# A change to a kernel

A Trainium2 kernel in raw Bass. Each change is traced through the code before it is run; then its result is given, and at the end why.

## The inputs

From the reference program:

~~~python
kernel_name = 'mk_macaron_d2_jaxref_r8_43f048'
~~~

The reference program's inputs, by name, type and shape:

~~~text
L0_attn_x: float32 [4, 512, 256]
L0_attn_Wq: float32 [256, 256]
L0_attn_bq: float32 [256]
L0_attn_Bq: float32 [16, 256]
L0_attn_Aq: float32 [256, 16]
L0_attn_Wk: float32 [256, 256]
L0_attn_bk: float32 [256]
L0_attn_Bk: float32 [16, 256]
L0_attn_Ak: float32 [256, 16]
L0_attn_Wv: float32 [256, 256]
L0_attn_bv: float32 [256]
L0_attn_Bv: float32 [16, 256]
L0_attn_Av: float32 [256, 16]
L0_attn_Wo: float32 [256, 256]
L0_attn_bo: float32 [256]
L0_attn_Bo: float32 [16, 256]
L0_attn_Ao: float32 [256, 16]
L0_ffn_W_base: float32 [256, 256]
L0_ffn_b_base: float32 [256]
L0_ffn_W_router: float32 [8, 256]
L0_ffn_A_w: float32 [8, 8, 256]
L0_ffn_B_w: float32 [8, 256, 8]
L1_attn_wq_down: float32 [256, 96]
L1_attn_q_norm_w: float32 [96]
L1_attn_wq_up: float32 [96, 2048]
L1_attn_wq_rope: float32 [96, 1024]
L1_attn_wkv_down: float32 [256, 64]
L1_attn_kv_norm_w: float32 [64]
L1_attn_wkv_up: float32 [64, 4096]
L1_attn_wk_rope: float32 [256, 64]
L1_attn_wo: float32 [2048, 256]
L1_ffn_gate_weight: float32 [32, 128, 256]
L1_ffn_up_weight: float32 [32, 128, 256]
L1_ffn_down_weight: float32 [32, 256, 128]
L1_ffn_topk_idx: int32 [2048, 4]
L1_ffn_topk_weight: float32 [2048, 4]
~~~

## The kernel

This version passes the check below. Parts that the changes do not touch are left out, as marked.

~~~python
from contextlib import ExitStack
import numpy as np
import concourse.bass as bass
from concourse import mybir
F32 = mybir.dt.float32
BF16 = mybir.dt.bfloat16
I32 = mybir.dt.int32
U32 = mybir.dt.uint32
ALU = mybir.AluOpType
ACT = mybir.ActivationFunctionType
AX = mybir.AxisListType.X
ds = bass.ds
P = 128
B, L, D = 4, 512, 256
TILES = B * L // P
TPB = L // P
KD = D // P
class Link:
    def __init__(self, eng, sem, tick=None):
        self.eng, self.sem, self.base, self.n, self.tick = eng, sem, 0, 0, tick
    def body(self, base):
        self.base, self.n = base, 0
    def __call__(self, ins):
        self.n += 1
        ins.then_inc(self.sem, 1)
        self.eng.wait_ge(self.sem, self.base + self.n)
        if self.tick is not None:
            stand(self.eng, self.tick)
# ... lines 29 to 37 stand in the diff
def row_scales(dve, link, r):
    for t in range(TILES):
        ins = dve.bn_aggr(r.mv[:, 2 * t:2 * t + 2], r.stats[:, 6 * t:6 * t + 6])
    link(ins)
    var = r.mv[:, :].rearrange("p (j c) -> p j c", c=2)[:, :, 1]
    link(dve.tensor_scalar(r.var[:, :], var, 1e-5, None, ALU.add))
    inverse_root(dve, link, r.var[:, :], r.rstd[:, :], r.tmp[:, :])
def layernorm(dve, r, b, xn, xn_ready):
    normal_rows(dve, r.x, b, r.mv, r.rstd, b * TPB, xn, xn_ready)
# ... lines 47 to 51 left out
class Rows:
    def __init__(self, ctx, nc):
# ... lines 54 to 56 left out
        self.var, self.rstd, self.tmp = sb("x_var", TILES), sb("x_rstd", TILES), sb("x_tmp", TILES)
NE, TOPK, INTER = 32, 4, 128
NC = TILES * TOPK
NBLK = 96
assert NBLK >= B * L * TOPK // P + NE - 1
class Scales:
    def __init__(self, ctx, nc, tag, cols):
        def sb(n, w):
# ... lines 65 to 77 stand in the diff
        dve.tensor_scalar(out[:, j * D:(j + 1) * D], x[:, t * D:(t + 1) * D], mv[:, 2 * (first + j):2 * (first + j) + 1],
                          rstd[:, first + j:first + j + 1], ALU.subtract, ALU.mult).then_inc(ready, 1)
def split3(pool, step, src, rest, hi, mid, lo, done):
    step(pool.tensor_copy(hi, src))
    step(pool.tensor_tensor(rest, src, hi, ALU.subtract))
    step(pool.tensor_copy(mid, rest))
    pool.tensor_tensor(lo, rest, mid, ALU.subtract).then_inc(done, 1)
# ... lines 85 to 87 left out
H, HD, HPG = 16, 16, 4
GROUPS = B * H // HPG
def first_layer(nc, block, sem_of, r, ident, ring, wt, wmain, wlora, iota, bias_qk, bias_v, bias_o, part_dram, slot, rows_dram,
                placed, early, middle, late, experts_in, weight, block_expert, dest, dest_in, table_dram, spare, first_loads,
                route_loads, row_loads, rest_loads):
    E, R = 8, 8
    NM = D + E + E * R
    Q_PART, K_PART = (0, 0, 1, 1, 0, 2), (0, 1, 0, 1, 2, 0)
    iota8, NREST = iota[:, 0:E], len(rest_loads(None, None))
    NT = len(Q_PART) * HD
    NR = 3 * HPG
    KC = NT + NR
    SLOT = H * L
# ... lines 101 to 121 stand in the diff
            out += [("ao", i - 1, k) for k in range(KD)]
        if p in TO and 0 <= g - 3 < GROUPS:
            out.append(("o", g - 3))
        if p in MX and 0 <= g - 1 < GROUPS:
            out.append(("mx", g - 1))
# ... lines 127 to 137 stand in the diff
            out.append(("v", i + 1, p - QV))
        if p == OP and 0 <= i - 1 < B:
            out += [("p", i - 1, u) for u in range(2)]
        return out
    points = [(i, p) for i in range(-2, B + 2) for p in range(PTS)]
    t_index = {key: n for n, key in enumerate(k for i, p in points for k in turn_units(i, p))}
    w_index = {key: n for n, key in enumerate(k for i, p in points for k in main_units(i, p))}
    chain = lambda n, b: b + (B if n == 2 else 0)
    with ExitStack() as ctx:
        def sb(n, shape, dt=F32):
            return ctx.enter_context(nc.sbuf_tensor(f"a0_{n}", shape, dt))
        def ps(n, cols=512):
            return ctx.enter_context(nc.psum_tensor(f"a0_{n}", [P, cols], F32))
        def sem(n):
            return sem_of(f"a0_{n}")
# ... lines 153 to 164 left out
        start, cnt, nbf, bend, off = (scratch(NE) for _ in range(5))
        cnti, past, owners, owner = scratch(NE, I32), scratch(NE), scratch(1), scratch(1, I32)
        assert free <= 3 * SLOT
        zero, place = run, dest[:, 0:NC]
# ... lines 169 to 177 left out
        xn, xT, xd = sb("xn", [P, TPB * D]), sb("xT", [P, KD * L]), sb("xd", [P, TPB * D])
        qf, rest, part = sb("qf", [P, 2 * L]), sb("rest", [P, L]), sb("part", [P, 2 * 3 * L], BF16)
        V = sb("V", [P, 3 * TPB * H * 32])
# ... lines 181 to 187 stand in the diff
        psU, psS, psW = ([ps(f"ps{n}{i}") for i in range(2)] for n in "USW")
        psO, psT = ps("psO"), ps("psT")
        (dstep, pstep, ptick, u_ready, u_free, s_ready, exp_done, pv_done, o_copied, t_ready, t_free, w_ready) = (sem(n) for n in (
            "dstep", "pstep", "ptick", "u_ready", "u_free", "s_ready", "exp_done", "pv_done", "o_copied", "t_ready",
            "t_free", "w_ready"))
        w_free = [sem(f"w_free{i}") for i in range(2)]
        (fn_ready, main_read, h_copied, gap_ready, ex_ready, h_gated, an_ready, xd_ready, o_read, biased, qf_ready, part_ready,
         mterm_ready, striped, pads_in, max_up, hid_ones) = (sem(n) for n in (
             "fn_ready", "main_read", "h_copied", "gap_ready", "ex_ready", "h_gated", "an_ready", "xd_ready", "o_read",
# ... lines 197 to 204 stand in the diff
        ab_bank = lambda n: (psU + psS)[n % 4][:, 0:D]
        def turned(eng, key):
            eng.wait_ge(t_ready, t_index[key] + 1)
# ... lines 208 to 217 left out
        def _(pe):
# ... lines 219 to 230 left out
            def side(i, p):
                for key in turn_units(i, p):
# ... lines 233 to 240 left out
                    elif kind == "x":
                        _, n, b, u = key
                        pe.wait_ge(fn_ready, TPB * chain(n, b) + 2 * u + 2)
                        turn(key, [(psT[:, (2 * j + k) * P:(2 * j + k + 1) * P],
                                    fxn[:, (2 * u + j) * D + k * P:(2 * u + j) * D + (k + 1) * P]) for j in range(2) for k in range(KD)])
                    elif kind == "h":
                        _, n, b = key
                        pe.wait_ge(h_gated, chain(n, b) + 1)
                        turn(key, [(psT[0:64, j * P:(j + 1) * P], hid[:, j * 64:(j + 1) * 64]) for j in range(TPB)])
                    elif kind == "q":
                        _, b, k = key
                        pe.wait_ge(an_ready, TPB * (b + 1))
                        turn(key, [(psT[:, j * P:(j + 1) * P], xn[:, j * D + k * P:j * D + (k + 1) * P]) for j in range(TPB)])
                    elif kind == "ao":
                        _, b, k = key
# ... lines 256 to 259 left out
                for key in main_units(i, p):
# ... lines 261 to 263 left out
                    if kind == "m":
                        _, n, b, j = key
# ... lines 266 to 269 left out
                    elif kind == "l":
                        _, n, b, c = key
# ... lines 272 to 275 left out
                    elif kind == "qk":
                        _, b, c = key
                        emptied(pe, ("q", b, KD - 1))
                        if b == 0 and c == 0:
                            pe.wait_ge(kept, 4)
# ... lines 281 to 283 left out
                    else:
                        _, b, u = key
                        emptied(pe, ("q" if kind == "v" else "ao", b, KD - 1))
                        if kind == "v" and b == 0 and u == 0:
                            pe.wait_ge(kept, 8)
# ... lines 289 to 312 left out
            def values(st):
                g, kt = st // 4, st % 4
# ... lines 315 to 320 left out
                pe.wait_ge(exp_done, 4 * st + 4)
                for c in range(HPG):
                    o = ((g // 4 % 3) * TPB + kt) * H + (g % 4) * HPG + c
                    ins = pe.matmul(psO[32 * c:32 * c + 32, :], V[:, o * 32:(o + 1) * 32],
                                    Pr[:, ((kt % 2) * 4 + c) * L:((kt % 2) * 4 + c + 1) * L],
# ... lines 326 to 328 left out
            def count():
                pe.wait_ge(hot_ready, 1)
                for q in range(CHUNKS):
                    c = slice(q * 512, (q + 1) * 512)
                    if q >= 2:
                        pe.wait_ge(drained, q - 1)
                    pe.matmul(psU[q % 2][:, :], oneb, hot[:, c], start=True, stop=True)
                    pe.matmul(psS[q % 2][:, :], lessb, hot[:, c], start=True, stop=True).then_inc(counted, 1)
            def absorb(lo, hi):
                if lo == 0:
                    pe.wait_ge(rest_in, 16 * NREST)
                    pe.wait_ge(drained, CHUNKS)
                for n in range(lo, hi):
                    k, c = ABSORB[n]
                    if n >= 4:
                        pe.wait_ge(kept, n - 3)
                    pe.matmul(ab_bank(n), lora_b[:, c * D + k * P:c * D + (k + 1) * P], lora_a[:, c * D:(c + 1) * D],
                              start=True, stop=True).then_inc(absorbed, 1)
# ... lines 347 to 355 stand in the diff
                if i == 0 and p == 0:
                    pe.wait_ge(kept, 8)
# ... lines 358 to 367 left out
        def _(act):
            for dst, src in route_loads(idx, upper, number[:, :]):
                act.dma_start(dst, src).then_inc(route_in, 16)
            def side(i, p):
                for key in turn_units(i, p):
# ... lines 373 to 383 left out
                    elif kind == "x":
                        act.copy(fxT[:, key[3] * 2 * D:(key[3] + 1) * 2 * D], psT[:, :]).then_inc(t_free, 1)
                    elif kind == "h":
                        act.copy(hidT[0:64, :], psT[0:64, :]).then_inc(t_free, 1)
                    elif kind == "q":
                        act.copy(xT[:, key[2] * L:(key[2] + 1) * L], psT[:, :]).then_inc(t_free, 1)
                    else:
                        act.activation(AOT[:, key[2] * L:(key[2] + 1) * L], psT[:, :], ACT.Identity,
                                       bias=bias_v[:, key[2]:key[2] + 1], scale=1.0).then_inc(t_free, 1)
                for key in main_units(i, p):
                    kind = key[0]
                    if kind == "m":
                        _, n, b, j = key
                        act.wait_ge(main_read, TPB * chain(n, b) + j + 1)
                        act.copy(hid[:, j * 64:(j + 1) * 64], bank(key)[:, D + E:NM]).then_inc(free_of(key), 1)
                    elif kind == "qk":
                        _, b, c = key
# ... lines 401 to 404 left out
                        act.activation(qf[:, (c % 2) * L:(c % 2 + 1) * L], bank(key)[:, :], ACT.Identity,
                                       bias=bias_qk[:, n:n + 1], scale=1.0 if c % 2 else HD ** -0.5).then_inc(free_of(key), 1)
                        released(act, key)
                        act.sem_inc(qf_ready, 1)
                    elif kind == "v":
                        _, b, u = key
                        produced(act, key)
                        if b == 0 and u == 0:
                            act.wait_ge(v_padded, 1)
                        if b >= 3:
                            act.wait_ge(pv_done, 16 * (b - 2))
# ... lines 416 to 426 stand in the diff
                        act.copy(counts[:, c], psU[q % 2][:, :])
                        act.copy(cums[:, c], psS[q % 2][:, :]).then_inc(drained, 1)
            for i, p in points:
                g, kt = 4 * i + p // 8, p // 2 % 4
                for c in (2 * (p % 2), 2 * (p % 2) + 1):
                    if live(g - 2):
                        st = 4 * (g - 2) + kt
# ... lines 434 to 439 stand in the diff
                    act.wait_ge(pv_done, 4 * (g - 2))
                    if g - 3 >= 1:
# ... lines 442 to 445 left out
        def _(dve):
            link = Link(dve, dstep)
            v3 = lambda t, c: t.rearrange("p (j c) -> p j c", c=c)
            def gate_row(n, b, j):
                key = ("m", n, b, j)
                produced(dve, key)
                ps = bank(key)
                link(dve.max(top[:, 8 * j:8 * j + 8], ps[:, D:D + E]))
# ... lines 454 to 460 stand in the diff
                link(dve.reciprocal(g1[:, :], den[:, :]))
                link(dve.tensor_tensor(g2[:, :], ex[:, :], g1[:, :], ALU.mult))
                io = iota8.unsqueeze(1).to_broadcast([P, 4, E])
                for c, out in ((0, G), (1, oh)):
# ... lines 465 to 470 stand in the diff
                link(ins)
                link(dve.tensor_tensor(G[:, :], G[:, :], oh[:, :], ALU.add))
                for j in range(TPB):
                    released(dve, ("m", n, b, j))
                hv = hid[:, :].rearrange("p (g r) -> p g r", r=R)
                dve.tensor_tensor(hv, hv, G[:, :].unsqueeze(2).to_broadcast([P, 32, R]), ALU.mult).then_inc(h_gated, 1)
# ... lines 477 to 485 left out
            def first_rows(b):
                if b == 0:
                    dve.wait_ge(first_in, 16 * len(first_loads))
                    link(row_stats(dve, r, b))
                    batch_scales(dve, link, r, b, sa)
                    normal_rows(dve, x, b, sa.mv, sa.rstd, 0, fxn, fn_ready)
                else:
                    turned(dve, ("q", b - 1, KD - 1))
                    normal_rows(dve, x, b, r.mv, r.rstd, b * TPB, fxn, fn_ready)
            def one_hot():
                dve.wait_ge(route_in, 16 * 4)
                link(dve.tensor_copy(idxf0, idx))
                dve.tensor_scalar(lessb, upper, -1.0, None, ALU.add)
                dve.tensor_tensor(ec(hot), idxf0.unsqueeze(1).to_broadcast([P, NE, NC]),
                                  iota[:, 0:NE].unsqueeze(2).to_broadcast([P, NE, NC]), ALU.is_equal).then_inc(hot_ready, 1)
            def absorb(lo, hi):
                if lo == 0:
                    dve.wait_ge(rest_in, 16 * NREST)
                    dve.tensor_scalar(bias_qk[:, 0:KD], bias_qk[:, 0:KD], HD ** -0.5, None, ALU.mult)
                for n in range(lo, hi):
                    k, c = ABSORB[n]
                    dve.wait_ge(absorbed, n + 1)
                    w = wt[:, (k * 4 + c) * D:(k * 4 + c + 1) * D]
                    dve.scalar_tensor_tensor(out=w, in0=ab_bank(n), scalar=0.5, in1=w, op0=ALU.mult, op1=ALU.add).then_inc(kept, 1)
            def places():
                dve.wait_ge(slots_ready, 1)
                dve.tensor_scalar(lowi, slot[:, :], P - 1, None, ALU.bitwise_and)
                link(dve.tensor_scalar(highi, slot[:, :], 7, None, ALU.logical_shift_right))
                dve.scalar_tensor_tensor(out=place, in0=lowi, scalar=float(NBLK), in1=highi, op0=ALU.mult,
                                         op1=ALU.add).then_inc(place_ready, 1)
            def scan():
                dve.wait_ge(drained, CHUNKS)
                dve.tensor_tensor_scan(run, one[:, 0:1].to_broadcast([P, W]), counts, 0.0, ALU.mult, ALU.add).then_inc(scanned, 1)
            def bases():
                dve.wait_ge(scanned, 1)
# ... lines 521 to 523 left out
                link(dve.tensor_scalar(cnti, cnt, float(P - 1), None, ALU.add))
                link(dve.tensor_scalar(cnti, cnti, 7, None, ALU.logical_shift_right))
                link(dve.tensor_copy(nbf, cnti))
                link(dve.tensor_tensor_scan(bend, one[:, 0:1].to_broadcast([P, NE]), nbf, 0.0, ALU.mult, ALU.add))
                link(dve.tensor_tensor(off, bend, nbf, ALU.subtract))
                dve.scalar_tensor_tensor(out=off, in0=off, scalar=float(P), in1=start, op0=ALU.mult,
                                         op1=ALU.subtract).then_inc(based, 1)
                link(dve.tensor_scalar(past, bend, iota[:, NBLK:NBLK + 1], None, ALU.is_le))
                link(dve.tensor_reduce(owners, past, AX, ALU.add))
                dve.tensor_scalar(owner, owners, float(NE - 1), None, ALU.min).then_inc(owned, 1)
# ... lines 534 to 540 left out
            def add(key, b, u):
                produced(dve, key)
                xj = x[:, (b * TPB + 2 * u) * D:(b * TPB + 2 * u + 2) * D]
                return dve.tensor_tensor(xj, bank(key)[:, :], xj, ALU.add).then_inc(free_of(key), 1)
# ... lines 545 to 551 left out
            def side(i, p):
# ... lines 553 to 555 left out
                if p in NRM and live(g - 3):
                    normalise(g - 3)
                if i == -2 and p == F1 + 1:
# ... lines 559 to 565 stand in the diff
                if i == -1 and p == QT:
                    absorb(0, 4)
                    first_rows(1)
                if i == -1 and QK < p <= QK + 4:
# ... lines 570 to 581 stand in the diff
                    if n == 2:
                        turned(dve, (("x", 1, 3, 1), ("q", 3, KD - 1), ("x", 2, 1, 1), ("x", 2, 2, 1))[b])
                    if n == 1:
# ... lines 585 to 624 stand in the diff
                    elif p == QLN:
                        turned(dve, ("x", 2, 0, 1) if b == B - 1 else ("x", 1, b, 1))
# ... lines 627 to 641 stand in the diff
            for i, p in points:
                g, kt = 4 * i + p // 8, p // 2 % 4
                for qt in (2 * (p % 2), 2 * (p % 2) + 1):
# ... lines 645 to 647 left out
                        dve.tensor_reduce(mx[g % 2][:, 4 * kt + qt:4 * kt + qt + 1], psU[n % 2][:, :], AX, ALU.max
                                          ).then_inc(u_free, 1)
                side(i, p)
# ... lines 651 to 656 stand in the diff
            pool.memset(V[:, :].rearrange("p (n c) -> p n c", c=32)[:, :, HD:HD + 1], 1.0).then_inc(v_padded, 1)
            def route(part):
                if part == 0:
                    pool.wait_ge(drained, CHUNKS)
                    pool.wait_ge(scanned, 1)
                    pool.wait_ge(based, 1)
                    step(pool.tensor_tensor(cums, cums, run, ALU.add))
                    step(pool.tensor_tensor(ec(cums), ec(cums), off.unsqueeze(2).to_broadcast([P, NE, NC]), ALU.add))
                elif part == 1:
                    step(pool.tensor_tensor(cums, cums, hot, ALU.mult))
                    n = W
                    while n > NC:
                        n //= 2
                        step(pool.tensor_tensor(cums[:, 0:n], cums[:, 0:n], cums[:, n:2 * n], ALU.add))
                else:
                    pool.tensor_copy(slot[:, :], cums[:, 0:NC]).then_inc(slots_ready, 1)
                    pool.wait_ge(slots_ready, 1)
                    pool.memset(zero, 0.0).then_inc(zeroed, 1)
            def entry(lo, hi):
                if lo == 0:
                    pool.wait_ge(table_clear, 16)
                    pool.wait_ge(place_ready, 1)
                for c in range(lo, hi):
                    scatter(pool, c, place, table_dram, number[:, c:c + 1], entered)
                pool.wait_ge(entered, 16 * hi)
            def bias(b):
                pool.wait_ge(an_ready, TPB * (b + 1))
                for j in range(TPB):
                    xj = x[:, (b * TPB + j) * D:(b * TPB + j + 1) * D]
                    pool.tensor_tensor(xj, xj, bias_o, ALU.add).then_inc(biased, 1)
                pool.wait_ge(biased, TPB * (b + 1))
            def terms(b, c):
# ... lines 689 to 693 left out
                    pool.wait_ge(part_saved[n % 2], 16 * (n // 2))
                split3(pool, step, qf[:, (c % 2) * L:(c % 2 + 1) * L], rest[:, :], part[:, o:o + L],
                       part[:, o + L:o + 2 * L], part[:, o + 2 * L:o + 3 * L], part_ready)
# ... lines 697 to 724 stand in the diff
                sp.dma_start(dst, src).then_inc(first_in, 16)
            sp.dma_start(*row_loads).then_inc(rows_in, 16)
            for dst, src in rest_loads(lora_b, lora_a):
                sp.dma_start(dst, src).then_inc(rest_in, 16)
            sp.dma_start(table_dram.rearrange("(p n) o -> p (n o)", p=P), spare).then_inc(table_clear, 16)
            sp.wait_ge(striped, 1)
            n = KS.shape[1] // (HPG * L)
            for c in range(HPG):
# ... lines 733 to 743 stand in the diff
                    for u in range(2):
                        for which in range(2):
                            sp.wait_ge(part_ready, 4 * b + 2 * u + which + 1)
# ... lines 747 to 753 left out
                        for dst, which, order in ((QS, 0, Q_PART), (KS, 1, K_PART)):
                            for t, c in enumerate(order):
                                o = (b % 2) * SLOT + u * SLOT // 2
# ... lines 757 to 770 stand in the diff
                        sp.dma_start(dst, src).then_inc(experts_in, 16)
                if i == B - 1:
# ... lines 773 to 775 left out
            sp.wait_ge(entered, 16 * NC)
# ... lines 777 to 780 left out
def picked_rows(out_dram, t):
    return out_dram[t * P * TOPK:(t + 1) * P * TOPK, :].rearrange("(p k) d -> p (k d)", k=TOPK)
def moe_stage(nc, block, sem_of, tag, r, ident, weights, weights_in, slot, half_weight, block_expert, rows_dram, placed,
# ... lines 784 to 787 left out
    NGRP = NBLK // GRP
    with ExitStack() as ctx:
        def sb(n, shape, dt=F32):
            return ctx.enter_context(nc.sbuf_tensor(f"{tag}_{n}", shape, dt))
        def ps(n):
            return [ctx.enter_context(nc.psum_tensor(f"{tag}_{n}{i}", [P, 512], F32)) for i in range(2)]
        def sem(n):
            return sem_of(f"{tag}_{n}")
        xg = sb("xg", [P, NX * GRP * D])
        xgT, sg, hm, hT, ys = sb("xgT", [P, 2 * D]), sb("sg", [P, 2 * P]), sb("hm", [P, 2 * P]), sb("hT", [P, 2 * P]), sb("ys", [P, 8 * D])
        pk = [t[:, i * TOPK * D:(i + 1) * TOPK * D] for t in (xg, ys) for i in range(2)]
        psX, psG, psH, psY = ps("psX"), ps("psG"), ps("psH"), ps("psY")
        turned, xT_ready, gu_done, sg_ready, hm_ready, h_turned, hT_ready, y_done, y_copied, added = (
            sem(n) for n in ("turned", "xT_ready", "gu_done", "sg_ready", "hm_ready",
                             "h_turned", "hT_ready", "y_done", "y_copied", "added"))
        made, kept = sem("made"), latent.kept if latent is not None else None
        block_in = [sem(f"block_in{i}") for i in range(NX)]
        saved = [sem(f"saved{i}") for i in range(NY)]
        picked = [sem(f"picked{i}") for i in range(NP)]
        @block.sync
        def _(sp):
# ... lines 809 to 815 left out
            for h in range(2):
                sp.wait_ge(placed[h], 16 * TPB * TOPK * B // 2)
# ... lines 818 to 824 left out
            for n in range(NY):
                sp.wait_ge(saved[n], 16 * (NBLK // NY))
            if result is not None:
                out, written = result
                for t in range(TILES + NP):
                    if t >= NP:
                        sp.wait_ge(added, (t - NP + 1) * TOPK)
# ... lines 832 to 837 left out
        def _(pool):
            pool.wait_ge(dest_in, 16)
            for b in range(NBLK):
# ... lines 841 to 843 left out
        def _(act):
            for b in range(NBLK + 3):
                if b < NBLK:
# ... lines 847 to 851 left out
                if 0 <= m < NBLK:
# ... lines 853 to 862 left out
            if latent is not None:
                la = latent
                for h in range(H1):
                    act.wait_ge(made, h + 1)
                    o = h * P + (DR if h % 2 == 0 else 0)
                    act.copy(la.qw[:, o:o + KVR], (psX + psG)[h % 4][0:QR, 0:KVR]).then_inc(kept, 1)
                for c in range(PAIRS):
                    act.wait_ge(made, H1 + c + 1)
                    act.copy(la.vo[:, c * D:(c + 1) * D], (psX + psG)[c % 4][:, 0:D]).then_inc(kept, 1)
                act.copy(la.identb[:, :], ident[:, :]).then_inc(kept, 1)
                act.copy(la.mask[:, :], la.maskf[:, :]).then_inc(kept, 1)
        @block.vector
        def _(dve):
            for b in range(NBLK + 1):
                if b < NBLK:
# ... lines 878 to 888 left out
            for t in range(TILES if result is not None else 0):
                xt = x[:, t * D:(t + 1) * D]
                dve.wait_ge(picked[t % NP], 16 * (t // NP + 1))
                for c in range(t * TOPK, (t + 1) * TOPK):
                    if c % TOPK:
                        dve.wait_ge(added, c)
                    dve.scalar_tensor_tensor(out=xt, in0=pk[t % NP][:, c % TOPK * D:(c % TOPK + 1) * D], scalar=half_weight[:, c:c + 1],
                                             in1=xt, op0=ALU.mult, op1=ALU.add).then_inc(added, 1)
        @block.tensor
        def _(pe):
            pe.wait_ge(weights_in[0], weights_in[1])
            expert = {}
            for b in range(-1, NBLK + 2):
                m = b + 1
                if m < NBLK:
# ... lines 904 to 912 left out
                if 0 <= b < NBLK:
                    expert[b] = pe.value_load(block_expert[0:1, b:b + 1], min_val=0, max_val=NE - 1)
# ... lines 915 to 924 left out
                if 0 <= m < NBLK:
# ... lines 926 to 937 left out
            if latent is not None:
                la = latent
                pe.wait_ge(la.loaded, 16 * len(la.loads))
                pe.wait_ge(y_copied, NBLK)
                for h in range(H1):
                    if h >= 4:
                        pe.wait_ge(kept, h - 3)
                    pe.matmul((psX + psG)[h % 4][0:QR, 0:KVR], la.qup[:, h * QR:(h + 1) * QR], la.kup[:, h * KVR:(h + 1) * KVR],
                              start=True, stop=True).then_inc(made, 1)
                for c in range(PAIRS):
                    pe.wait_ge(kept, H1 + c - 3)
# ... lines 949 to 956 left out
class Latent:
    def __init__(self, ctx, nc):
        def sb(n, shape, dt=F32):
            return ctx.enter_context(nc.sbuf_tensor(f"la_{n}", shape, dt))
# ... lines 961 to 966 left out
    def prepare(self, ctx, nc, a, loaded, kept):
# ... lines 968 to 971 left out
        self.kept = kept
def latent_stage(nc, block, sem_of, r, ident, la, slot, rows_dram, placed, spare, picks, half_weight, out_dram, reloads, experts_in):
    AT = {3: 0, 2: 512, 0: 896, 1: 1024}
    BANKS = ((3,), (2, 0), (1,))
# ... lines 976 to 984 left out
    STORES = {9: (0, 2), 10: (2, 3), 11: (3, 6), 12: (6, 9), 13: (9, 12), 14: (12, 14), 15: (14, 16)}
    x = r.x
    def side_unit(S):
        b, s = S // H1, S % H1
        if b + 1 < B:
            for kind, at in (("x", X_AT), ("d", D_AT), ("k", K_AT)):
# ... lines 991 to 999 left out
    for S in range(STEPS):
# ... lines 1001 to 1005 left out
    with ExitStack() as ctx:
        def sb(n, shape, dt=F32):
            return ctx.enter_context(nc.sbuf_tensor(f"a1_{n}", shape, dt))
        def sem(n):
            return sem_of(f"a1_{n}")
        pk = [picks[:, i * TOPK * D:(i + 1) * TOPK * D] for i in range(NP)]
        added, picked = sem("added"), [sem(f"picked{i}") for i in range(NP)]
# ... lines 1013 to 1023 left out
        ss, sv, sr, st = sb("ss", [P, 8]), sb("sv", [P, 8]), sb("sr", [P, 8]), sb("st", [P, 8])
# ... lines 1025 to 1029 left out
        xd, mv, var, rstd, tmp = sb("xd", [P, TPB * D]), sb("mv", [P, 8]), sb("var", [P, 4]), sb("rstd", [P, 4]), sb("tmp", [P, 4])
# ... lines 1031 to 1034 left out
        (dstep, pstep, u_ready, u_free, xn_ready, ss_ready, kv_ready, kn_ready, q_part, q_ready, a_done, nb_ready,
         exp_done, quotient, turned, pT_ready, v_done, o_copied, out_done, ptick, xd_ready) = (sem(n) for n in (
# ... lines 1037 to 1043 left out
        def _(pe):
# ... lines 1045 to 1155 left out
        def _(act):
# ... lines 1157 to 1204 left out
        def _(pool):
            step = Link(pool, pstep, ptick)
# ... lines 1207 to 1227 left out
            for h in range(STEPS):
                S = h - 2
                b, s = S // H1, S % H1
                if h < HEADS:
                    if S >= 1 and 1 <= (S - 1) // H1 and (S - 1) % H1 in STORES:
                        bb, hi = (S - 1) // H1 - 1, STORES[(S - 1) % H1][1]
                        pool.wait_ge(placed[bb % 2], 16 * (bb // 2 * TPB * TOPK + hi))
                    pool.wait_ge(q_part, h + 1)
                    qh, rows = q[h % 4], slice(64 * (h % 2), 64 * (h % 2) + 64)
                    pool.tensor_tensor(qh[rows, :], qh[rows, :], t2[rows, (h // 2 % 2) * L:(h // 2 % 2 + 1) * L],
                                       ALU.add).then_inc(q_ready, 1)
# ... lines 1239 to 1244 left out
            for n in range(2):
                pool.wait_ge(placed[n], 16 * TPB * TOPK * (B // 2))
        @block.sync
        def _(sp):
            for t in range(TILES):
                if t >= NP:
                    sp.wait_ge(added, (t - NP + 1) * TOPK)
                sp.dma_start(pk[t % NP], picked_rows(out_dram, t)).then_inc(picked[t % NP], 16)
            (first, first_src), (low, low_src), (high, high_src) = reloads
            sp.wait_ge(added, TILES * TOPK)
# ... lines 1255 to 1262 left out
        def _(dve):
            link = Link(dve, dstep)
            def add_rows(t):
                xt = x[:, t * D:(t + 1) * D]
                dve.wait_ge(picked[t % NP], 16 * (t // NP + 1))
                for c in range(t * TOPK, (t + 1) * TOPK):
                    if c % TOPK:
                        dve.wait_ge(added, c)
                    dve.scalar_tensor_tensor(out=xt, in0=pk[t % NP][:, c % TOPK * D:(c % TOPK + 1) * D], scalar=half_weight[:, c:c + 1],
                                             in1=xt, op0=ALU.mult, op1=ALU.add).then_inc(added, 1)
            def first_rows(b):
                dve.wait_ge(added, (b + 1) * TPB * TOPK)
# ... lines 1275 to 1312 left out
            def divide(s, k):
                dve.wait_ge(exp_done, NBK * s + k + 1)
                lo, hi = min(BANKS[k]), max(BANKS[k]) + 1
                step = max(hi - lo - 1, 1)
# ... lines 1317 to 1328 left out
            def expert_rows(b, lo, hi):
                for j in range(lo, hi):
                    t = b * TPB + j
                    dve.tensor_scalar(xd[:, j * D:(j + 1) * D], x[:, t * D:(t + 1) * D], mv[:, 2 * j:2 * j + 1],
                                      rstd[:, j:j + 1], ALU.subtract, ALU.mult).then_inc(xd_ready, 1)
            for t in range(TPB):
                add_rows(t)
            dve.wait_ge(la.kept, PREPARED)
# ... lines 1337 to 1340 left out
            for S in range(HEADS):
# ... lines 1342 to 1356 left out
                if b >= 1:
                    if s in O_AT:
# ... lines 1359 to 1361 left out
                        ins = dve.tensor_tensor(x[:, t * D:(t + 1) * D], psU[:, 0:D], x[:, t * D:(t + 1) * D],
                                                ALU.add).then_inc(u_free, 1)
# ... lines 1364 to 1368 left out
                    if s == XD_AT:
                        if b >= 2:
                            dve.wait_ge(placed[(b - 2) % 2], 16 * TPB * TOPK * ((b - 2) // 2 + 1))
                        expert_rows(b - 1, 0, TPB)
            b = B - 1
            dve.wait_ge(placed[(b - 1) % 2], 16 * TPB * TOPK * ((b - 1) // 2 + 1))
# ... lines 1375 to 1386 left out
def latent_layout(a):
# ... lines 1388 to 1401 left out
    rows = lambda t: t.reshape(TPB, P, DR // 2).transpose(1, 0, 2).reshape(P, P)
# ... lines 1403 to 1421 left out
def ffn_layout(a):
    g = lambda n: np.asarray(a["L0_ffn_" + n])
    E, R = g("A_w").shape[0:2]
# ... lines 1425 to 1434 left out
def moe_layout(a):
    g = lambda n: np.asarray(a["L1_ffn_" + n])
    half = lambda w: w.transpose(2, 0, 1).reshape(KD, P, NE, INTER)
# ... lines 1438 to 1448 left out
def program(nc, a, out):
# ... lines 1450 to 1453 left out
    with ExitStack() as ctx:
        def sb(n, shape, dt=F32):
            return ctx.enter_context(nc.sbuf_tensor(n, shape, dt))
        def sem(n):
            return ctx.enter_context(nc.semaphore(n))
# ... lines 1459 to 1461 left out
        block_expert, weight = sb("block_expert", [1, NBLK], I32), sb("weight", [P, NC])
        arena = sb("arena", [P, NE * (KD * 2 * INTER + D)])
        experts_in, latent_in, latent_kept, written, dest_in = (sem(n) for n in (
            "experts_in", "latent_in", "latent_kept", "written", "dest_in"))
        placed = [[sem(f"m{m}_placed{i}") for i in range(2)] for m in (1, 2)]
        half = arena.shape[1] // 6
# ... lines 1468 to 1473 left out
        with ExitStack() as c:
# ... lines 1475 to 1478 left out
            first_layer(
                nc, block, sem, r, ident, arena, aw, wmain, wlora, iota, bqk, bv, bo[:, :], part_dram, slot, rows_dram, placed[0],
# ... lines 1481 to 1489 left out
        moe = lambda tag, placed, loads, latent, result: moe_stage(
            nc, block, sem, tag, r, ident, arena[:, :], (experts_in, 16 * loads), slot, weight, block_expert, rows_dram, placed,
            outs_dram, dest, dest_in, latent, result)
        with ExitStack() as c:
# ... lines 1494 to 1497 left out
            latent_stage(nc, block, sem, r, ident, la, slot, rows_dram, placed[1], arena[:, 4 * half:],
# ... lines 1499 to 1514 left out
~~~

## The check

Each version is built for the chip and then run in the instruction-level simulator with its race detector on. The run must end, and the outputs must be finite and agree with the reference within bounds. A version can fail by a data race, a semaphore race, a deadlock, NaN or inf, wrong values, a read of memory that it has not written, or a refusal by the build. The simulator fills memory that was never written with NaN and refuses most reads of bytes that still belong to an earlier tile.

## Change 1, to the kernel above

~~~diff
--- before.py
+++ after.py
@@ -29,9 +29,13 @@
 def stand(eng, tick):
     eng.sem_inc(tick, 1)
 def inverse_root(dve, link, v, y, t):
+    root_guess(dve, link, v, y, t)
+    root_steps(dve, link, v, y, t, 3)
+def root_guess(dve, link, v, y, t):
     link(dve.tensor_scalar(t.bitcast(I32), v.bitcast(I32), 1, None, ALU.logical_shift_right))
     link(dve.tensor_scalar(y.bitcast(I32), t.bitcast(I32), -1.0, float(0x5F3759DF), ALU.mult, ALU.add))
-    for _ in range(3):
+def root_steps(dve, link, v, y, t, n):
+    for _ in range(n):
         link(dve.scalar_tensor_tensor(out=t, in0=y, scalar=-0.5, in1=y, op0=ALU.mult, op1=ALU.mult))
         link(dve.tensor_tensor(t, t, v, ALU.mult))
         link(dve.scalar_tensor_tensor(out=y, in0=t, scalar=1.5, in1=y, op0=ALU.add, op1=ALU.mult))
@@ -65,13 +69,19 @@
             return ctx.enter_context(nc.sbuf_tensor(f"{tag}_{n}", [P, w], F32))
         self.mv, self.var, self.rstd, self.tmp = sb("mv", 2 * cols), sb("var", cols), sb("rstd", cols), sb("tmp", cols)
 def batch_scales(dve, link, r, b, sc):
+    scales_begin(dve, link, r, b, sc)
+    scales_end(dve, link, sc)
+def scales_end(dve, link, sc):
+    root_steps(dve, link, sc.var[:, :], sc.rstd[:, :], sc.tmp[:, :], 2)
+def scales_begin(dve, link, r, b, sc):
     for j in range(TPB):
         t = b * TPB + j
         ins = dve.bn_aggr(sc.mv[:, 2 * j:2 * j + 2], r.stats[:, 6 * t:6 * t + 6])
     link(ins)
     var = sc.mv[:, :].rearrange("p (j c) -> p j c", c=2)[:, :, 1]
     link(dve.tensor_scalar(sc.var[:, :], var, 1e-5, None, ALU.add))
-    inverse_root(dve, link, sc.var[:, :], sc.rstd[:, :], sc.tmp[:, :])
+    root_guess(dve, link, sc.var[:, :], sc.rstd[:, :], sc.tmp[:, :])
+    root_steps(dve, link, sc.var[:, :], sc.rstd[:, :], sc.tmp[:, :], 1)
 def normal_rows(dve, x, b, mv, rstd, first, out, ready):
     for j in range(TPB):
         t = b * TPB + j
@@ -101,21 +111,22 @@
     PTS = 32
     x = r.x
     TO, NRM, SPLIT, MX = (1, 9, 17, 25), (2, 10, 18, 26), 0, (4, 12, 20, 28)
-    F1, F2 = 7, 25
-    QSC, QLN, QT, QK, QV = 0, 1, 2, 3, 7
-    AT, OP, OA, OST, OSC = 19, 20, 21, 23, 24
+    F1, F2 = 20, 33
+    TX, GM, GAP, GA, GB, TH, LM, LA, ST, SB, SE, XD = 1, (2, 3, 4, 5), 6, 7, 8, 9, 10, 11, {1: 12, 2: 13}, 14, 16, 18
+    QSC, QLN, QT, QK, QV = (7, 11), 13, 14, 15, 17
+    AT, OP, OA, OST, OSC = 19, 20, 21, 23, (29, 30)
     def ffn_at(i, p, step):
-        for n, at, b in ((1, F1, i + 2), (2, F2, i - 1), (2, F2 - PTS, i - 2)):
-            if p == at + step and 0 <= b < B:
+        for n, at, b in ((1, F1, i + 2), (1, F1 - PTS, i + 1), (2, F2 - PTS, i - 2)):
+            if p == at + (step[n] if isinstance(step, dict) else step) and 0 <= b < B:
                 return n, b
         return None
     def turn_units(i, p):
         g = 4 * i + p // 8
         out = []
-        if ffn_at(i, p, 1):
-            out += [("x",) + ffn_at(i, p, 1) + (u,) for u in range(2)]
-        if ffn_at(i, p, 7):
-            out.append(("h",) + ffn_at(i, p, 7))
+        if ffn_at(i, p, TX):
+            out += [("x",) + ffn_at(i, p, TX) + (u,) for u in range(2)]
+        if ffn_at(i, p, TH):
+            out.append(("h",) + ffn_at(i, p, TH))
         if p == QT and 0 <= i + 1 < B:
             out += [("q", i + 1, k) for k in range(KD)]
         if p == AT and 0 <= i - 1 < B:
@@ -127,11 +138,11 @@
         return out
     def main_units(i, p):
         out = []
-        for step, js in ((2, (0, 1)), (3, (2,)), (4, (3,))):
+        for j, step in enumerate(GM):
             if ffn_at(i, p, step):
-                out += [("m",) + ffn_at(i, p, step) + (j,) for j in js]
-        if ffn_at(i, p, 8):
-            out += [("l",) + ffn_at(i, p, 8) + (c,) for c in range(2)]
+                out.append(("m",) + ffn_at(i, p, step) + (j,))
+        if ffn_at(i, p, LM):
+            out += [("l",) + ffn_at(i, p, LM) + (c,) for c in range(2)]
         if QK <= p < QK + 4 and 0 <= i + 1 < B:
             out.append(("qk", i + 1, p - QK))
         if QV <= p < QV + 2 and 0 <= i + 1 < B:
@@ -181,7 +192,8 @@
         Pr = sb("P", [P, 2 * HPG * L])
         mx = [sb(f"mx{i}", [P, 16]) for i in range(2)]
         mrest, mterm, identb = sb("mrest", [P, 16]), sb("mterm", [P, TPB * NR], BF16), sb("identb", [P, P], BF16)
-        stripes = Pr[0:3, 0:4 * L].bitcast(BF16)[:, 0:7 * L]
+        stripes, blank = Pr[0:3, 0:4 * L].bitcast(BF16)[:, 0:7 * L], Pr[:, 4 * L:8 * L]
+        blanked, wiped = sem("blanked"), [sem(f"wiped{i}") for i in range(2)]
         Osb, AO, rec = sb("Osb", [P, L]), sb("AO", [P, TPB * D]), sb("rec", [P, 16])
         sa, s2, sd = (Scales(ctx, nc, f"a0_s{n}", TPB) for n in ("a", "2", "d"))
         AOT, fxn = xT, xn
@@ -197,8 +209,8 @@
              "biased", "qf_ready", "part_ready", "mterm_ready", "striped", "pads_in", "max_up", "hid_ones"))
         part_saved, terms_in = ([sem(f"{n}{i}") for i in range(2)] for n in ("part_saved", "terms_in"))
         (first_in, route_in, rest_in, v_padded, hot_ready, counted, drained, scanned, based, absorbed, kept, zeroed,
-         rows_clear, owned, owner_in, rows_in, slots_ready, place_ready, table_clear, entered) = (sem(n) for n in ("first_in", "route_in", "rest_in", "v_padded", "hot_ready", "counted", "drained",
-                                         "scanned", "based", "absorbed", "kept", "zeroed", "rows_clear",
+         owned, owner_in, rows_in, slots_ready, place_ready, table_clear, entered) = (sem(n) for n in ("first_in", "route_in", "rest_in", "v_padded", "hot_ready", "counted", "drained",
+                                         "scanned", "based", "absorbed", "kept", "zeroed",
                                          "owned", "owner_in", "rows_in", "slots_ready", "place_ready",
                                          "table_clear", "entered"))
         ABSORB = [(k, c) for c in range(4) for k in range(KD)]
@@ -347,9 +359,9 @@
             pe.wait_ge(first_in, 16 * len(first_loads))
             pe.wait_ge(hid_ones, 1)
             for i, p in points:
-                if i == -2 and p == F1 + 5:
+                if i == -2 and p == F1 + GAP:
                     count()
-                if i == -2 and p == F1 + 9:
+                if i == -2 and p == F1 + LA:
                     absorb(0, 4)
                 if i == -1 and p == QK + 2:
                     absorb(4, 8)
@@ -416,11 +428,11 @@
                         o = ((b % 3) * TPB + 2 * u) * H * 32
                         act.copy(V[:, o:o + 2 * H * 32].rearrange("p (j c) -> p j c", c=32)[:, :, 0:HD],
                                  bank(key)[:, :].rearrange("p (j c) -> p j c", c=HD)).then_inc(free_of(key), 1)
-                if ffn_at(i, p, 5):
-                    k = chain(*ffn_at(i, p, 5))
+                if ffn_at(i, p, GAP):
+                    k = chain(*ffn_at(i, p, GAP))
                     act.wait_ge(gap_ready, k + 1)
                     act.activation(ex[:, :], gap[:, :], ACT.Exp).then_inc(ex_ready, 1)
-                if i == -2 and p == F1 + 5:
+                if i == -2 and p == F1 + GAP:
                     for q in range(CHUNKS):
                         act.wait_ge(counted, q + 1)
                         c = slice(q * 512, (q + 1) * 512)
@@ -434,6 +446,8 @@
                         act.wait_ge(s_ready, 4 * st + c + 1)
                         if st >= 2 and c == 0:
                             act.wait_ge(pv_done, st - 1)
+                        if st == 0 and c == 0:
+                            act.wait_ge(wiped[0], 16 * 6)
                         o = ((kt % 2) * 4 + c) * L
                         act.activation(Pr[:, o:o + L], psS[c % 2][:, :], ACT.Exp).then_inc(exp_done, 1)
                 if p % 8 == 0 and live(g - 3):
@@ -454,7 +468,7 @@
                 xj = x[:, (b * TPB + j) * D:(b * TPB + j + 1) * D]
                 dve.scalar_tensor_tensor(out=xj, in0=ps[:, 0:D], scalar=0.5, in1=xj, op0=ALU.mult, op1=ALU.add)
                 dve.max_index(topi[:, 8 * j:8 * j + 8], top[:, 8 * j:8 * j + 8], ps[:, D:D + E]).then_inc(main_read, 1)
-            def gates(n, b):
+            def gates_begin(n, b):
                 k = chain(n, b)
                 dve.wait_ge(ex_ready, k + 1)
                 link(dve.tensor_scalar(den[:, :], ex[:, :], 1.0, None, ALU.add))
@@ -465,6 +479,7 @@
                     ic = v3(idxf[:, :], 8)[:, :, c:c + 1].to_broadcast([P, 4, E])
                     ins = dve.tensor_tensor(v3(out[:, :], 8), io, ic, ALU.is_equal)
                 link(ins)
+            def gates_end(n, b):
                 for gt, out in ((g1, G), (g2, oh)):
                     gc = gt[:, :].unsqueeze(2).to_broadcast([P, 4, E])
                     ins = dve.tensor_tensor(v3(out[:, :], 8), v3(out[:, :], 8), gc, ALU.mult)
@@ -559,7 +574,7 @@
                     dve.tensor_scalar(wlora[64:65, :], wlora[64:65, :], 0.5, None, ALU.mult)
                     one_hot()
                     dve.tensor_copy(identb[:, :], ident[:, :])
-                if i == -2 and p == F1 + 7:
+                if i == -2 and p == F1 + TH:
                     dve.wait_ge(rows_in, 16)
                     for late_batch in range(1, B):
                         row_stats(dve, r, late_batch)
@@ -570,12 +585,12 @@
                     terms(p - QK - 1)
                 if i == -1 and p == QK + 2:
                     absorb(4, 8)
-                if i == -1 and p == F1 + 7:
+                if i == -1 and p == F1 + TH:
                     scan()
-                if i == -1 and p == F1 + 12:
+                if i == 0 and p == 0:
                     dve.tensor_scalar(weight[:, :], weight[:, :], 0.5, None, ALU.mult)
                     bases()
-                if i == 1 and p == 0:
+                if i == 1 and p == 3:
                     places()
                 if ffn_at(i, p, 0) and ffn_at(i, p, 0) != (1, 1):
                     n, b = ffn_at(i, p, 0)
@@ -585,40 +600,45 @@
                         first_rows(b)
                     else:
                         normal_rows(dve, x, b, s2.mv, s2.rstd, 0, fxn, fn_ready)
-                for step, js in ((2, (0, 1)), (3, (2,)), (4, (3,))):
+                for j, step in enumerate(GM):
                     if ffn_at(i, p, step):
-                        for j in js:
-                            gate_row(*ffn_at(i, p, step), j)
-                if ffn_at(i, p, 5):
-                    n, b = ffn_at(i, p, 5)
+                        gate_row(*ffn_at(i, p, step), j)
+                if ffn_at(i, p, GAP):
+                    n, b = ffn_at(i, p, GAP)
                     dve.wait_ge(main_read, TPB * (chain(n, b) + 1))
                     link(dve.tensor_tensor(gap[:, :], v3(top[:, :], 8)[:, :, 1], v3(top[:, :], 8)[:, :, 0], ALU.subtract))
                     dve.sem_inc(gap_ready, 1)
                     link(dve.tensor_copy(idxf[:, :], topi[:, :]))
-                if ffn_at(i, p, 6):
-                    gates(*ffn_at(i, p, 6))
-                if ffn_at(i, p, 9):
-                    n, b = ffn_at(i, p, 9)
+                if ffn_at(i, p, GA):
+                    gates_begin(*ffn_at(i, p, GA))
+                if ffn_at(i, p, GB):
+                    gates_end(*ffn_at(i, p, GB))
+                if ffn_at(i, p, LA):
+                    n, b = ffn_at(i, p, LA)
                     for c in range(2):
                         add(("l", n, b, c), b, c)
-                if ffn_at(i, p, 10):
-                    n, b = ffn_at(i, p, 10)
+                if ffn_at(i, p, ST):
+                    n, b = ffn_at(i, p, ST)
                     for c in range(2):
                         released(dve, ("l", n, b, c))
                     link(row_stats(dve, r, b))
-                if ffn_at(i, p, 11) and ffn_at(i, p, 11)[0] == 2:
-                    batch_scales(dve, link, r, ffn_at(i, p, 11)[1], sd)
-                if ffn_at(i, p, 12) and ffn_at(i, p, 12)[0] == 2:
-                    b = ffn_at(i, p, 12)[1]
+                if ffn_at(i, p, SB) and ffn_at(i, p, SB)[0] == 2:
+                    scales_begin(dve, link, r, ffn_at(i, p, SB)[1], sd)
+                if ffn_at(i, p, SE) and ffn_at(i, p, SE)[0] == 2:
+                    scales_end(dve, link, sd)
+                if ffn_at(i, p, XD) and ffn_at(i, p, XD)[0] == 2:
+                    b = ffn_at(i, p, XD)[1]
                     if b >= 1:
                         dve.wait_ge(placed[(b - 1) % 2], 16 * TPB * TOPK * ((b - 1) // 2 + 1))
                     normal_rows(dve, x, b, sd.mv, sd.rstd, 0, xd, xd_ready)
                 b = i + 1
                 if 0 <= b < B:
-                    if p == QSC and b == 0:
+                    if p == QSC[0] and b == 0:
                         row_scales(dve, link, r)
-                    elif p == QSC:
-                        batch_scales(dve, link, r, b, sa)
+                    elif p == QSC[0]:
+                        scales_begin(dve, link, r, b, sa)
+                    elif p == QSC[1] and b >= 1:
+                        scales_end(dve, link, sa)
                     if p == QLN and b == 0:
                         turned(dve, ("x", 1, b, 1))
                         normal_rows(dve, x, b, r.mv, r.rstd, 0, xn, an_ready)
@@ -627,15 +647,18 @@
                         normal_rows(dve, x, b, sa.mv, sa.rstd, 0, xn, an_ready)
                 b = i - 1
                 if 0 <= b < B:
-                    if p in (OA, OA + 1):
+                    if p == OA:
                         dve.wait_ge(biased, TPB * (b + 1))
-                        add(("p", b, p - OA), b, p - OA)
+                        for u in range(2):
+                            add(("p", b, u), b, u)
                     if p == OST:
                         for u in range(2):
                             released(dve, ("p", b, u))
                         link(row_stats(dve, r, b))
-                    if p == OSC:
-                        batch_scales(dve, link, r, b, s2)
+                    if p == OSC[0]:
+                        scales_begin(dve, link, r, b, s2)
+                    if p == OSC[1]:
+                        scales_end(dve, link, s2)
             dve.memset(oneb, 1.0)
             dve.memset(one, 1.0)
             dve.memset(hidT[64:65, :], 1.0).then_inc(hid_ones, 1)
@@ -651,6 +674,7 @@
         @block.gpsimd
         def _(pool):
             step = Link(pool, pstep, ptick)
+            pool.memset(blank, 0.0).then_inc(blanked, 1)
             step(pool.memset(stripes, 0.0))
             pool.memset(stripes[:, 3 * L:4 * L], -1.0).then_inc(striped, 1)
             step(pool.memset(V[:, :], 0.0))
@@ -697,28 +721,28 @@
                 pool.wait_ge(part_ready, n + 1)
             def rows(b, lo, hi):
                 if b == 0 and lo == 0:
-                    pool.wait_ge(rows_clear, 16 * 12)
+                    for n in range(2):
+                        pool.wait_ge(wiped[n], 16 * 6)
                 for n in range(lo, hi):
                     j = n // TOPK
                     pool.wait_ge(xd_ready, b * TPB + j + 1)
                     scatter(pool, b * TPB * TOPK + n, slot, rows_dram, xd[:, j * D:(j + 1) * D], placed[b % 2])
                 if b < B - 1 or hi == TPB * TOPK:
                     pool.wait_ge(placed[b % 2], 16 * (b // 2 * TPB * TOPK + hi))
-            for i in range(-2, B + 2):
+            for i in range(0, B + 2):
                 b = i + 1
-                if 1 <= b < B:
+                if i < B:
+                    bias(i)
+                if i == 0:
+                    for part_of in range(3):
+                        route(part_of)
+                if 1 <= i <= 3:
+                    entry((0, 22, 43)[i - 1], (22, 43, 64)[i - 1])
+                if b < B:
                     for c in range(4):
                         terms(b, c)
-                for q, lo, hi in ((0, 0, 4), (1, 4, 10), (2, 10, 16)):
-                    if 0 <= i - 2 < B:
-                        rows(i - 2, lo, hi)
-                    if i == 0:
-                        route(q)
-                    if i in (1, 2, 3):
-                        n = 22 + 21 * (i - 2)
-                        entry(n + 7 * q if i > 1 else (0, 8, 15)[q], n + 7 * q + 7 if i > 1 else (8, 15, 22)[q])
-                    if q == 0 and 0 <= i < B:
-                        bias(i)
+                if 0 <= i - 2 < B:
+                    rows(i - 2, 0, TPB * TOPK)
         @block.sync
         def _(sp):
             for dst, src in first_loads:
@@ -733,11 +757,13 @@
                 sp.dma_start(KS[NT + 3 * c:NT + 3 * c + 3, :].rearrange("r (n q) -> r n q", q=HPG * L),
                              stripes[:, (3 - c) * L:(7 - c) * L].unsqueeze(1).to_broadcast([3, n, HPG * L])
                              ).then_inc(pads_in, 16)
-            def clear(lo, hi):
-                w = zero.shape[1]
+            def clear(half, source):
+                w = source.shape[1]
                 rows = rows_dram.rearrange("(p j) d -> p (j d)", p=P)
-                for n in range(lo, hi):
-                    sp.dma_start(rows[:, n * w:(n + 1) * w], zero).then_inc(rows_clear, 16)
+                for n in range(6 * half, 6 * half + 6):
+                    sp.dma_start(rows[:, n * w:(n + 1) * w], source).then_inc(wiped[half], 16)
+            sp.wait_ge(blanked, 1)
+            clear(0, blank)
             for i in range(-2, B + 2):
                 b = i + 1
                 if 0 <= b < B:
@@ -757,14 +783,14 @@
                                 sp.dma_start(dst[HD * t:HD * t + HD, o:o + SLOT // 2].rearrange("d (h q) -> d h q", q=L),
                                              part_dram[b, which, c, u * P:(u + 1) * P, :].rearrange("(h d) q -> d h q", d=HD)
                                              ).then_inc(terms_in[u], 16)
-                if i in (0, 1):
-                    if i == 0:
-                        sp.wait_ge(owned, 1)
-                        sp.dma_start(block_expert[0:1, :], owner[0:NBLK, 0:1]).then_inc(owner_in, 16)
-                        sp.wait_ge(zeroed, 1)
-                    clear(6 * i, 6 * i + 6)
+                if i == 0:
+                    sp.wait_ge(owned, 1)
+                    sp.dma_start(block_expert[0:1, :], owner[0:NBLK, 0:1]).then_inc(owner_in, 16)
+                    sp.wait_ge(zeroed, 1)
+                    clear(1, zero)
                 if i == 2:
-                    sp.wait_ge(rows_clear, 16 * 12)
+                    for n in range(2):
+                        sp.wait_ge(wiped[n], 16 * 6)
                     sp.wait_ge(owner_in, 16)
                     sp.wait_ge(place_ready, 1)
                     for dst, src in early:
~~~

### Trace

1. The diff, in order.
- `inverse_root` is cut into `root_guess` and `root_steps`. `batch_scales` becomes `scales_begin` (guess and 1 step) and `scales_end` (2 steps).
- New point table: F1=20, F2=33, named steps, QSC pair, QT=14, QK=15, QV=17, OSC pair. `ffn_at` gets a wrapped entry and a dict step. `turn_units` and `main_units` follow it.
- `blank` = `Pr[:, 4L:8L]`. `rows_clear` gives way to `blanked`, `wiped[0..1]`.
- PE `count` and `absorb` points move, and so does the ACT exp of the gap. ACT waits `wiped[0]` at `st == 0`.
- DVE: `gates` is split; `scan`, `bases`, `places` move; both `p` adds happen at OA.
- Pool: memset of `blank`; the loop is reordered (bias, route, entry, terms, rows).
- SP: `clear(0, blank)` before the loop, `clear(1, zero)` at i=0.

2. Arithmetic of the root. Before: guess and 3 steps. Now `scales_begin` does guess + 1 and `scales_end` 2, on the same `var`, `rstd`, `tmp`. Does anything touch them in between? `sa` begins at (i,7), ends at 11, and is read at QLN=13. `s2` has 29, 30, then is read by layer 2 at (i+1,1) for b=(i+1)-2=i-1, the same batch. `sd` has p=15, 17, 19. No other user falls inside; each step is linked. The values match three steps.

3. `ffn_at`. Layer 1: p=20+step, b=i+2, or p=step-12, b=i+1. Layer 2: p=1+step, b=i-2.
- First trip: batch 0 at i=-2, p=20; m at 22..25, GAP 26, GA 27, GB 28, h 29, l 30, add 31, and ST (12) lands at (-1,0) with b=0.
- Middle: batch 2 starts at (0,20), ST (1,0).
- Last: layer 2 batch 3 at i=5, p=1 to 19, inside range(-2,6).
One step never matches both layers, since 20+s, s-12 and 1+s differ. `fn_ready`, `main_read`, `h_gated` need order b, then 4+b: layer 1 batch 3 is at i=1, layer 2 batch 0 at (2,1). The order holds.

4. `fxn` is `xn`. Is it overwritten before PE turns it?
- QLN at (i,13), b=i+1, waits `("x",1,b,1)`, turned at (i-1,21). For b=3, i=2, it waits `("x",2,0,1)`, turned at (2,2), the last writer's reader.
- Layer 1 at (i,20), b=i+2, waits `("q", b-1, KD-1)`, turned at (i,14). `first_rows(1)` sits at (-1,14) after the QLN of 13, and from DVE PE's q turn needs only `an_ready`.
- Layer 2: b=0 at (2,1) waits `("x",1,3,1)`; b=1 at (3,1) waits `("q",3,KD-1)`; then `("x",2,1,1)` and `("x",2,2,1)`. Each names the preceding use.

5. `AOT` is `xT`, and v now ends at 18 with `ao` at 19, next to each other. Could ACT's ao copy land while PE reads xT for v? ACT itself copies qk 3 and v 1 out at p=18, after `produced(act, key)`, in its strict FIFO queue before p=19. PE matmuls finish in program order, so all readers of xT are finished. The other direction: q copies at (i,14) follow a PE turn that stands behind the p matmuls of (i-1,20). Closed.

6. Overlap at p=17, i=-1: PE does absorb(4,8), qk c=2, then v u=0 with `kept` 8. DVE at 14 does absorb(0,4) (`kept` 4), at 16 terms(0), at 17 terms(1) then absorb(4,8). PE's absorb asks `kept` 1..4, present from 14. terms(1) needs qf of c=1, from p=16. Hence `kept` reaches 8 without needing v. qk c=0 at 15 waits `kept` 4, supplied at 14. PE's first absorb is at (-2,31), after count at (-2,26) with one_hot at (-2,21); ACT drains at 26.

7. Statistics. `row_scales` runs at (-1,7), after late stats at (-2,29) and batch 0 stats at (-1,0). Batch 1's own stats overwrite only at (0,0), after. `first_rows(1)` at (-1,14) reads `r.mv` then ready. OST at 23 follows both adds at 21 and `released`.

8. The psT turns: o at 1, 9, 17, 25; x at 2 and 21; h at 10 and 29; q 14; ao 19; mx 4, 12, 20, 28. Layer 2's x at p=2 needs psT emptied by DVE's normalise at p=2, which precedes DVE's m wait at 3. h at 10 needs `h_gated` from DVE p=9 and normalise at 10. No cycle.

9. Pool order. i=0: bias(0) needs `an_ready` 4, (-1,13). route needs `scanned` (-1,29) and `based` (0,0). DVE at (0,0) needs scores of batch 0, whose terms DVE made at (-1,16..19) and SP moves at i=-1, so Pool's loop is not needed. DVE's `biased` waits at (i,21) ask for bias(i-1). DVE's XD at (3,19) waits `placed` of batch 0, done in Pool's i=2. The dropped i=-2, -1 trips had no work: `1 <= b`, `0 <= i`. Last trip i=5 does rows(3). No deadlock.

10. Does bias race with DVE on x? Bias of batch i follows all four `an_ready` rows, DVE's last reads of that batch; the next use waits `biased`. Closed.

11. Clears. rows_dram has 96·128·256/128 = 24576 columns a partition, and `zero` has W=32·64=2048, so 12 pieces. `blank` is 4·512=2048, matching. Each `wiped` ends at 6·16=96 and every waiter asks 96, so no partial count is ambiguous. All 16s together mean landed, as the Trainium skill's DMA page says.

12. Who else touches `blank`? Pool writes it, signalling `blanked`; SP waits, then reads. Stripes lie in columns 0..4L, disjoint. ACT's first write of `Pr` is st=0 at (0,16), behind `wiped[0]` 96; odd kt comes later on the same queue. PE reads Pr after `exp_done`. The lora and routing scratch lines are left out, but they stand before `Pr` is created, so no alias onto it is shown.

13. `zero` is `run`: memset in route(2) after `slots_ready`, on the same Pool queue as the last cums work; DVE's reads of run end before `based`. SP waits `zeroed`, and before i=2 loads it waits both `wiped`. Pool's rows waits both as well. The scratch hand-over (lines 153-164) and the `middle` loads (773-775) are left out; the printed waits cover the moved reads.

14. Weighing: no fault was found. The riskiest new access is the DMA read of `blank` inside `Pr`, closed by `act.wait_ge(wiped[0], 16 * 6)`; next is the `xT` reuse at 18/19, closed by ACT's own v copies. Remaining doubt lies in the unprinted waits around the moved points. The forecast is a pass.

Verdict before the run: it passes the check (chance of passing: 82 in 100).

### Result

The version failed with a data race.

~~~text
RaceCondition: Single-core race (core 0)
READ(bo) without proper synchronization with prior op WRITE(bo) that updates a0_rest_in to 96, but this READ only waited on a0_rest_in >= 0. The prior op is SDMA packets on HWDGE queue of SP (qSPDynamicHW) engines 0,1,2,3,4,5,6,7,8,9,10,11,12,13,14,15 (#11 on engine 0).
Prior Instruction I-5701 :  SP DMACopy out=[dt.float32@bo_set:[[256, 128], [1, 256]]] in=[dt.float32@in_at_bias_o_set:[[256, 128], [1, 256]]] queue=qSPDynamicHW mode=Copy oob_is_err=True cce_op=AluOpType.bypass single_packet=False ant_dge_precooked=True  update:S[a0_rest_in]+=16
Current Instruction I-5019 :  PL TensorTensor wait:S[a0_an_ready]>=4 out=[dt.float32@x_set:[[4096, 128], [1, 256]]] in=[dt.float32@x_set:[[4096, 128], [1, 256]], dt.float32@bo_set:[[256, 128], [1, 256]]] op=AluOpType.add  update:S[a0_biased]++1
~~~

## Trying a fix

Pool's first `bias(0)` add reads `bo` (`bias_o`), which one of the SP loads on `rest_in` writes, bringing it to 96; Pool has waited only for `an_ready` >= 4. DVE gives that count with its rows at (-1,13), before `absorb(0, 4)` at (-1,14) waits `rest_in`, so it carries no news of the load. In the old loop `route(0)` stood before `bias(0)`, and its wait on `scanned` followed DVE's `rest_in` wait. The line `bias(i)`, moved ahead of `route(part_of)`, set the fault off. Pool needs the full count before its first read of `bias_o`. A wait inside `bias` supplies it and keeps the new order. Of the printed readers, PE's qk waits `kept`, which DVE raises after its own wait, and ACT's biases come after that; no other printed reader shows this slip.

~~~diff
--- before.py
+++ after.py
@@ -705,4 +705,6 @@
                 pool.wait_ge(entered, 16 * hi)
             def bias(b):
+                if b == 0:
+                    pool.wait_ge(rest_in, 16 * NREST)
                 pool.wait_ge(an_ready, TPB * (b + 1))
                 for j in range(TPB):
~~~

`16 * NREST` is the full count of `rest_in`, so all the rest loads have landed before Pool reads `bo`; later batches follow in Pool's order. SP issues these loads before its first printed wait, so the new wait closes no cycle. The remaining risk is a second fault behind this one, likely in left-out scratch lines that the moved `bases` and `places` use. A pass is the likelier outcome. Chance of passing: 82 in 100.

The patched version passed the check.

The run passed, which confirms that Pool's first read of `bo` lacked the wait. The patch cures the fault: `bias(0)` now waits for the loads themselves. It gives up only the start of `bias(0)` before those loads land; the new Pool order stays. The message shows only that the load of `bo` brings `rest_in` to 96. `rest_loads` is not printed, so whether this load is the last of them, and whether `16 * NREST` equals 96, is not shown. The wait covers `bo` either way, since `NREST` counts all the loads of that list. The run does not test the change's hunks singly, and the patched version was not run on a chip.

## Why change 1 failed

The rule is in the Trainium skill's DMA page: only the full completion count says that a DMA's data has landed. An engine that reads the data is covered by that wait itself, or by a wait on something ordered after it. Before the change `bias` had the second kind, through the waits of `route(0)`, and held none of its own. A chip is exposed too: a late load would give a stale `bo` (not run).

The trace in hindsight. Step 9 went wrong, and step 10 repeated the gap. Step 9 says "bias(0) needs `an_ready` 4" and goes on to look for deadlock; it takes that semaphore as the whole need of the instruction. Step 10 asks about races of bias with DVE "on x" and closes, without naming the second input in `pool.tensor_tensor(xj, xj, bias_o, ALU.add)`.

The printed code showed the lost ordering, though not which load list holds `bias_o`; the message settles that. The diff of the Pool loop shows `bias(i)` moving from behind `route(q)` to the front, and `route`'s first part shows the waits that it then no longer follows. Step 6 placed DVE's `absorb(0, 4)` at point 14 while step 9 put `an_ready` 4 at point 13, so both numbers were on the page, and both hold.

Step 13's "the printed waits cover the moved reads" is false for the moved read of `bias_o`. Step 14's "no fault was found" and its choice of `blank` as the riskiest access fall with this. Step 11's 12 clear pieces and 96 per `wiped` semaphore hold.

To carry over. When a change moves a call earlier on an engine's queue, list every operand of its instructions, constants loaded by DMA included. For each, find the wait that covers its load or last write, since that wait may belong to a call it used to follow and have come through another engine.
